# A change to a kernel

A Trainium2 kernel in Tile for eight cores. Each change is traced through the code before it is run; then its result is given, and at the end why.

## The inputs

From the reference program:

~~~python
kernel_name = 'mk_perceiver_d1_seqx_r4_3a2d67'
~~~

The reference program's inputs, by name, type and shape, before any split over the cores:

~~~text
x: bfloat16 [64, 64, 256]
ctx_1024: bfloat16 [64, 256, 256]
L0_xattn_Wq: bfloat16 [256, 256]
L0_xattn_bq: bfloat16 [256]
L0_xattn_Wk: bfloat16 [256, 256]
L0_xattn_bk: bfloat16 [256]
L0_xattn_Wv: bfloat16 [256, 256]
L0_xattn_bv: bfloat16 [256]
L0_xattn_Wo: bfloat16 [256, 256]
L0_xattn_bo: bfloat16 [256]
L0_attn_w_qkv: bfloat16 [256, 768]
L0_attn_b_qkv: bfloat16 [768]
L0_attn_w_out: bfloat16 [256, 256]
L0_attn_b_out: bfloat16 [256]
L0_ffn_w_gate: bfloat16 [1024, 256]
L0_ffn_w_up: bfloat16 [1024, 256]
L0_ffn_w_down: bfloat16 [256, 1024]
~~~

## The kernel

This version passes the check below.

~~~python
from contextlib import ExitStack
from concourse import mybir, bass
import concourse.tile as tile
from concourse.masks import make_identity
BF = mybir.dt.bfloat16
F16 = mybir.dt.float16
F32 = mybir.dt.float32
AF = mybir.ActivationFunctionType
OP = mybir.AluOpType
AX = mybir.AxisListType
PSUM = bass.MemoryType.PSUM
MAGIC = 1536.0
NEG = -1.0e38
EPS = 1e-5
CORES = [list(range(8))]
WARM = 8
DEFAULT = {"obv": "D", "fyc": "D", "fmx": "D", "h": "D", "fs": "D", "qd": "D", "kT": "D", "va": "A", "ox": "D", "yT": "D", "lnev": "D", "sqd": "D", "skd": "D", "svd": "A", "o2": "D", "wabs": "A", "wev": "D", "hi": "D"}
ORDER = """
dcon pcon warm dcon2 lnst0 lnst1 bipe lnrs0 pk01 bidv pk00 lnrs1 kT01 bip kT00@A lnxn0 pv00 bid lnxn1 lnpt0 va00
lnpt1 pv01 lnev0@A lnev1 wg1o pk11 va01 pv10 kT11 wabs q10 pv11 va10@D pk21 qd10 va11 pk20 kT21@A q00 kT20@A q11
qd00 pv30 qd11@A pk31 obv0 va30 s000 kT31@A s001 q01 e000 pv21 obv1@Q qd01 e001 s011 va21@D wps pk10 e011 wpt
s010 wg1 kT10 s201 e010 po00 obp0 e201 s101 obr0 wg1w po01 wg2o e101 xb3 wtern s100 xb0 s111 e100 pk30 xb1 nx0
pv20 e111 xb2 kT30 s110 va20 s211 e110 tx0 po10 ox0 e211 s300 po11 e300 s310 nx1 s200 e310 tx1 pw0 ox1 wtp e200
x10 pw1 st0 s311 x11 po20 e311 st1 s301 wev s210 ve0 wg2 e301 rs0 obp1 pv31 obr1 e210 po30 xn0 x1b0 va31 po21
x1b1 po31 nx2 nx3 tx2 pt0 ox2 tx3 pw2 yT0 ox3@A sk01 x12 sk00 st2 skd01@A x1b2 sq01 sq00 skd00 sqd01@A sv01
sqd00 pw3 svd01 sv00 x13 wg2w zs00 open svd00 st3 x1b3 ve1 rs1 zs01 ze00 xn1 ze01 pt1 p20 yT1 sk11 n20 sv10
skd11@A sq10 sv11 svd10 sqd10 p21 svd11 sk10 n21 t20 sq11 skd10 o20@A t21 sqd11@A o21 w20 w21 x20 zs11 x21 fst1
zs10 fyc1 frs1 ze11 fst0 fya1 frs0 ze10 fsc1 fmx1 fyc0@A p23 fyi1 fya0 p22 n23 fpt1 n22 t23 o23@A fyT1 t22 fsc0
w23 o22@A gu11 x23 fmx0@Q fyi0 fst3 fpt0 w22 sg11 gu10 fyT0 frs3 x22 fyc3 fst2 fya3 up11 frs2 fsc3 fyc2@A gu01
h11@Q fyi3 sg10 fya2 up10 fsc2 fpt3 fmx3@Q sg01 gu00 fyT3 fmx2@Q fyi2 up01 h10 am11 h01@Q gu30 sg00 am10 up00
fm1 fpt2 sg30 gu31 h00@Q fyT2 up30 hi1 am01 gu20 fs1@Q sg31 h30@Q am00 up31 ph1 fm0 sg20 gu21 h31@Q up20 hi0 hT1
ph0 am30 sg21 fs0@Q py1 h20@Q up21 hT0 am31 py0 h21@Q fin1 fm3 snd1 fin0 fs3@Q hi3@A am21 snd0 out1 am20 ph3 fm2
hi2 fs2@Q hT3 ph2 py3 hT2 py2 fin3 snd3 out0 fin2 snd2 out3 out2
"""
def input_shard_spec():
    a = ("core_a", "core_b", "hbm")
    return {
        "x": (a, None, None),
        "ctx_1024": (a, None, None),
        "L0_ffn_w_gate": (a, None),
        "L0_ffn_w_up": (a, None),
        "L0_ffn_w_down": (None, a),
    }
def kernel(tc, ins, outs):
    nc = tc.nc
    with (
        tc.tile_pool(name="cst", bufs=1) as cst,
        tc.tile_pool(name="big", bufs=1) as big,
        tc.tile_pool(name="wk", bufs=1) as wk,
        tc.tile_pool(name="psS", bufs=2, space=PSUM) as psS,
        tc.tile_pool(name="psM", bufs=4, space=PSUM) as psM,
    ):
        nc.scalar.preload_act_table_set("exp_and_others")
        x_sb = cst.tile([128, 4, 256], BF, name="x_sb")
        cT = cst.tile([128, 2, 2048], BF, name="cT")
        wT = cst.tile([128, 4, 2, 256], BF, name="wT")
        wqkv = cst.tile([128, 2, 768], BF, name="wqkv")
        wout = cst.tile([128, 2, 256], BF, name="wout")
        brow = cst.tile([4, 128], BF, name="brow")
        brow2 = cst.tile([8, 128], BF, name="brow2")
        bo_b = cst.tile([128, 2, 256], BF, name="bo_b")
        wgu = cst.tile([128, 2, 256], BF, name="wgu")
        wdn = cst.tile([128, 2, 128], BF, name="wdn")
        def rows(ap):
            return ap.rearrange("(c p) f -> p c f", p=128)
        cv = ins["ctx_1024"][:, :, :].rearrange("b t f -> (b t) f")
        xv = rows(ins["x"][:, :, :].rearrange("b t f -> (b t) f"))
        ld = nc.sync.dma_start
        def ldw(i):
            n = ["Wq", "Wk", "Wv", "Wo"][i]
            nc.sync.dma_start_transpose(out=wT[:, i], in_=ins["L0_xattn_" + n][:, :])
        def ldc(g):
            nc.sync.dma_start_transpose(out=cT[:, :, 512 * g : 512 * g + 512], in_=cv[512 * g : 512 * g + 512, :])
        lda = nc.scalar.dma_start
        ld(out=x_sb[:, 0:2], in_=xv[:, 0:2])
        def ldb(dst, n):
            lda(out=dst, in_=ins[n][:].rearrange("(c p) -> c p", p=128))
        ldb(brow[0:2, :], "L0_xattn_bq")
        ldb(brow[2:4, :], "L0_xattn_bk")
        lda(out=x_sb[:, 2:4], in_=xv[:, 2:4])
        ldb(brow2[0:2, :], "L0_xattn_bv")
        ldb(brow2[2:8, :], "L0_attn_b_qkv")
        ldw(1)
        ldc(0)
        ldw(0)
        ldw(2)
        ldc(1)
        ldc(2)
        ldw(3)
        ldc(3)
        lda(out=wgu[:, 0], in_=ins["L0_ffn_w_gate"][:, :])
        lda(out=wgu[:, 1], in_=ins["L0_ffn_w_up"][:, :])
        lda(out=wdn[:], in_=rows(ins["L0_ffn_w_down"][:, :]))
        for i, n in enumerate(["L0_xattn_bo", "L0_attn_b_out"]):
            ld(out=bo_b[:, i], in_=ins[n][:].unsqueeze(0).to_broadcast([128, 256]))
        ld(out=wqkv[:], in_=rows(ins["L0_attn_w_qkv"][:, :]))
        ld(out=wout[:], in_=rows(ins["L0_attn_w_out"][:, :]))
        mhalf = cst.tile([128, 4], F32, name="mhalf")
        nc.vector.memset(mhalf[:], -0.5)
        junk_in = cst.tile([128, 512], BF, name="junk_in")
        nc.vector.memset(junk_in[:], 1.0)
        wsum = cst.tile([128, 4], F32, name="wsum")
        nc.vector.memset(wsum[:], 0.0)
        ident = cst.tile([128, 128], BF, name="ident")
        make_identity(nc, ident[:])
        ones = cst.tile([128, 128], F32, name="ones")
        magic = cst.tile([128, 1], F32, name="magic")
        ident16 = cst.tile([128, 128], F16, name="ident16")
        mask8 = cst.tile([128, 8], F32, name="mask8")
        mask2 = cst.tile([128, 2], F32, name="mask2")
        vaug = big.tile([128, 16, 16, 17], BF, name="vaug")
        vaug2 = big.tile([128, 4, 16, 2, 17], BF, name="vaug2")
        cneg = cst.tile([128, 8, 64], BF, name="cneg")
        bias = cst.tile([128, 12], F32, name="bias")
        bmask = cst.tile([128, 4, 2], F32, name="bmask")
        orow = cst.tile([128, 2, 256], F32, name="orow")
        BQ, BK, BV, BQ2, BK2, BV2 = 0, 2, 4, 6, 8, 10
        xnT = big.tile([128, 2, 512], BF, name="xnT")
        qbd = big.tile([128, 2, 2, 512], BF, name="qbd")
        kT = big.tile([128, 2, 2048], BF, name="kT")
        rec_all = big.tile([128, 16, 8], F32, name="rec_all")
        xb = big.tile([128, 4, 256], F32, name="xb")
        x1 = big.tile([128, 4, 256], F32, name="x1")
        x1b = big.tile([128, 4, 256], F32, name="x1b")
        x2 = big.tile([128, 4, 256], F32, name="x2")
        mine = big.tile([128, 4, 256], BF, name="mine")
        wmean = cst.tile([128, 4], F32, name="wmean")
        wall = big.tile([128, 8, 6, 128], BF, name="wall")
        wparts = cst.tile([128, 8, 4], F32, name="wparts")
        wv3 = [wgu[:, 0], wgu[:, 1], wdn[:].rearrange("p c f -> p (c f)")]
        ov = outs[0][:, :, :].rearrange("b t f -> (b t) f").rearrange("(r c p) f -> c p r f", p=128, c=4)
        ops, T = {}, {}
        def op(*names):
            def deco(fn):
                for n in names:
                    key, idx = n if isinstance(n, tuple) else (n, ())
                    ops[key + "".join(map(str, idx))] = (fn, idx)
                return fn
            return deco
        def each(key, *dims):
            out = [()]
            for d in dims:
                out = [o + (k,) for o in out for k in range(d)]
            return [(key, o) for o in out]
        def psum(shape, key, dt=F32):
            T[key] = psM.tile(shape, dt, name="m" + key, tag="m")
            return T[key]
        def copy(eng, out, in_):
            if eng == "A":
                nc.scalar.copy(out, in_)
            else:
                nc.vector.tensor_copy(out, in_)
        def add_bias(eng, out, in_, col):
            if eng == "A":
                nc.scalar.activation(out, in_, AF.Identity, bias=bias[:, col : col + 1])
            else:
                nc.vector.tensor_scalar(out, in_, bias[:, col : col + 1], None, op0=OP.add)
        def q_blocks(eng, dst, src, col):
            for h in range(2):
                if eng == "A":
                    c = col if col < 2 else col - 4
                    nc.scalar.activation(
                        dst[:, h], src, AF.Identity, bias=bmask[:, c, h : h + 1], scale=mask2[:, h : h + 1]
                    )
                else:
                    nc.vector.tensor_scalar(
                        dst[:, h], src, bias[:, col : col + 1], mask2[:, h : h + 1], op0=OP.add, op1=OP.mult
                    )
        def wtile(shape, key, dt=BF, **kw):
            T[key] = wk.tile(shape, dt, name=key, **kw)
            return T[key]
        @op("dcon")
        def _(e):
            nc.vector.tensor_reduce(mask8[:], ident[:].rearrange("p (h e) -> p h e", e=16), axis=AX.X, op=OP.add)
            nc.vector.tensor_reduce(mask2[:], mask8[:].rearrange("p (j h) -> p h j", h=2), axis=AX.X, op=OP.add)
        @op("dcon2")
        def _(e):
            nc.vector.memset(ones[:], 1.0)
            nc.vector.memset(magic[:], MAGIC)
            nc.vector.tensor_copy(ident16[:], ident[:])
            nc.vector.memset(vaug[:, :, :, 16:17], 1.0)
        @op("pcon")
        def _(e):
            nc.gpsimd.memset(vaug2[:], 0.0)
            for b in range(2):
                nc.gpsimd.memset(vaug2[64 * b : 64 * b + 64, :, :, b, 16:17], 1.0)
            nc.gpsimd.memset(cneg[:], 0.0)
            for b in range(2):
                nc.gpsimd.affine_select(
                    out=cneg[64 * b : 64 * b + 64],
                    in_=cneg[64 * b : 64 * b + 64],
                    compare_op=OP.is_ge,
                    fill=NEG,
                    base=0,
                    pattern=[[0, 8], [1, 64]],
                    channel_multiplier=-1,
                )
        @op("warm")
        def _(e):
            junk_ps = psS.tile([128, 512], F32, name="junk_ps", tag="S")
            for _ in range(WARM):
                nc.tensor.matmul(junk_ps[:], ident[:], junk_in[:], start=True, stop=True)
        @op(*each("lnst", 2))
        def _(e, h):
            st, mv = wtile([128, 2, 6], f"lst{h}", F32), wtile([128, 2, 2], f"lmv{h}", F32)
            for i in range(2):
                nc.vector.bn_stats(st[:, i], x_sb[:, 2 * h + i])
            for i in range(2):
                nc.vector.bn_aggr(mv[:, i], st[:, i])
            nc.vector.tensor_scalar(wtile([128, 2], f"lve{h}", F32)[:], mv[:, :, 1], EPS, None, op0=OP.add)
        @op(*each("lnrs", 2))
        def _(e, h):
            nc.gpsimd.tensor_tensor(wtile([128, 2], f"lrs{h}", F32)[:], T[f"lve{h}"][:], mhalf[:, 0:2], op=OP.pow)
        def normal(dst, src, mv, rs):
            nc.vector.tensor_scalar(dst, src, mv, rs, op0=OP.subtract, op1=OP.mult)
        @op(*each("lnxn", 2))
        def _(e, h):
            xn = wtile([128, 2, 256], f"lxn{h}")
            for i in range(2):
                normal(xn[:, i], x_sb[:, 2 * h + i], T[f"lmv{h}"][:, i, 0:1], T[f"lrs{h}"][:, i : i + 1])
        @op(*each("lnpt", 2))
        def _(e, h):
            pt = psum([128, 2, 256], f"lpt{h}", BF)
            for i in range(2):
                for c in range(2):
                    nc.tensor.transpose(
                        pt[:, c, i * 128 : i * 128 + 128], T[f"lxn{h}"][:, i, c * 128 : c * 128 + 128], ident[:]
                    )
        @op(*each("lnev", 2))
        def _(e, h):
            copy(e, xnT[:, :, h * 256 : h * 256 + 256], T[f"lpt{h}"][:])
            if h == 1:
                nc.vector.tensor_scalar(wparts[:, 0], xnT[:, 0, 256:260], 0.0, None, op0=OP.mult)
        @op("bipe")
        def _(e):
            nc.tensor.transpose(psum([128, 4], "bi", BF)[:], brow[:], ident[0:4, 0:4])
        def masked_bias(i, c):
            nc.vector.tensor_tensor(
                bmask[:, 2 * i : 2 * i + 2],
                bias[:, c : c + 2].unsqueeze(2).to_broadcast([128, 2, 2]),
                mask2[:].unsqueeze(1).to_broadcast([128, 2, 2]),
                op=OP.mult,
            )
        @op("bidv")
        def _(e):
            nc.vector.tensor_copy(bias[:, 0:4], T["bi"][:])
            masked_bias(0, BQ)
        @op("bip")
        def _(e):
            nc.tensor.transpose(psum([128, 8], "bi2", BF)[:], brow2[:], ident[0:8, 0:8])
        @op("bid")
        def _(e):
            nc.vector.tensor_copy(bias[:, 4:12], T["bi2"][:])
            masked_bias(1, BQ2)
        @op(*each("obv", 2))
        def _(e, i):
            bv_b = wtile([128, 2, 128], f"bvb{i}")
            for hg in range(2):
                c = (BV, BV2)[i] + hg
                if e == "Q":
                    nc.gpsimd.tensor_scalar(bv_b[:, hg], ones[:], bias[:, c : c + 1], 1.0, op0=OP.mult, op1=OP.mult)
                else:
                    nc.vector.tensor_scalar(bv_b[:, hg], ones[:], bias[:, c : c + 1], None, op0=OP.mult)
        @op(*each("obp", 2))
        def _(e, i):
            pr = psum([128, 256], f"obp{i}")
            W = (wT[:, 3], wout)[i]
            for hg in range(2):
                nc.tensor.matmul(pr[:], T[f"bvb{i}"][:, hg], W[:, hg], start=hg == 0, stop=hg == 1)
        @op(*each("obr", 2))
        def _(e, i):
            nc.vector.tensor_tensor(orow[:, i], T[f"obp{i}"][:], bo_b[:, i], op=OP.add)
        @op(*each("xb", 4))
        def _(e, g):
            nc.gpsimd.tensor_tensor(xb[:, g], x_sb[:, g], orow[:, 0], op=OP.add)
        @op(*each("q", 2, 2))
        def _(e, hg, h):
            pq = psum([128, 256], f"q{hg}{h}")
            for ic in range(2):
                nc.tensor.matmul(
                    pq[:],
                    wT[:, 0, ic, hg * 128 : hg * 128 + 128],
                    xnT[:, ic, h * 256 : h * 256 + 256],
                    start=ic == 0,
                    stop=ic == 1,
                )
        @op(*each("qd", 2, 2))
        def _(e, hg, h):
            q_blocks(e, qbd[:, hg, :, h * 256 : h * 256 + 256], T[f"q{hg}{h}"][:], BQ + hg)
        @op(*each("pk", 4, 2))
        def _(e, g, hg):
            pk = psum([128, 512], f"pk{g}{hg}")
            for ic in range(2):
                nc.tensor.matmul(
                    pk[:],
                    wT[:, 1, ic, hg * 128 : hg * 128 + 128],
                    cT[:, ic, g * 512 : g * 512 + 512],
                    start=ic == 0,
                    stop=ic == 1,
                )
        @op(*each("kT", 4, 2))
        def _(e, g, hg):
            add_bias(e, kT[:, hg, g * 512 : g * 512 + 512], T[f"pk{g}{hg}"][:], BK + hg)
        @op(*each("pv", 4, 2))
        def _(e, g, b):
            pv = psum([128, 2, 256], f"pv{g}{b}")
            for kc in range(2):
                for ic in range(2):
                    c = 4 * g + 2 * b + kc
                    nc.tensor.matmul(
                        pv[:, kc], cT[:, ic, c * 128 : c * 128 + 128], wT[:, 2, ic], start=ic == 0, stop=ic == 1
                    )
        @op(*each("va", 4, 2))
        def _(e, g, b):
            c0 = 4 * g + 2 * b
            copy(e, vaug[:, c0 : c0 + 2, :, 0:16], T[f"pv{g}{b}"][:].rearrange("p k (h e) -> p k h e", e=16))
        @op(*each("s", 4, 2, 2))
        def _(e, g, b, jp):
            bb = 2 * g + b
            s = T[f"s{g}{b}{jp}"] = psS.tile([128, 2, 2, 2, 2, 64], F32, name="s", tag="S")
            for kc in range(2):
                for hg in range(2):
                    for jj in range(2):
                        r = 64 * jp + 32 * jj
                        nc.tensor.matmul(
                            s[:, jj, kc, hg],
                            kT[r : r + 32, hg, bb * 256 + kc * 128 : bb * 256 + kc * 128 + 128],
                            qbd[r : r + 32, hg, :, bb * 64 : bb * 64 + 64],
                            start=True,
                            stop=True,
                            tile_position=(r, 0),
                        )
        @op(*each("e", 4, 2, 2))
        def _(e, g, b, jp):
            ex = wtile([128, 2, 2, 2, 2, 64], f"e{g}{b}{jp}")
            nc.scalar.activation(ex[:], T[f"s{g}{b}{jp}"][:], AF.Exp, scale=0.25)
        @op(*each("po", 4, 2))
        def _(e, g, b):
            if b == 0:
                psum([128, 2, 8, 17], f"po{g}")
            for i in range(8):
                for hg in range(2):
                    for kc in range(2):
                        nc.tensor.matmul(
                            T[f"po{g}"][64 * hg : 64 * hg + 64, b, i],
                            T[f"e{g}{b}{i // 4}"][:, (i // 2) % 2, kc, hg, i % 2],
                            vaug[:, 4 * g + 2 * b + kc, 8 * hg + i],
                            start=kc == 0,
                            stop=kc == 1,
                        )
        def normalize(v, slot, key):
            on = wtile([128, 2, 8, 16], key)
            nc.vector.reciprocal(rec_all[:, slot : slot + 2], v[:, :, :, 16])
            nc.vector.tensor_tensor(
                on[:],
                v[:, :, :, 0:16],
                rec_all[:, slot : slot + 2].unsqueeze(3).to_broadcast([128, 2, 8, 16]),
                op=OP.mult,
            )
        def out_T(key, on):
            pt = psum([128, 2, 128], key, BF)
            for b in range(2):
                nc.tensor.transpose(pt[:, b], on[:, b].rearrange("p i e -> p (i e)"), ident[:])
        def out_T2(e, key, pt):
            oT = wtile([128, 2, 128], key)
            copy(e, oT[:].rearrange("p h (b q) -> p h b q", b=2), pt[:].rearrange("p b (h q) -> p h b q", h=2))
        def out_proj(key, oT, W):
            pw = psum([128, 256], key)
            for hg in range(2):
                nc.tensor.matmul(pw[:], oT[:, hg], W[:, hg], start=hg == 0, stop=hg == 1)
        @op(*each("nx", 4))
        def _(e, g):
            normalize(T[f"po{g}"][:], 2 * g, f"on{g}")
        @op(*each("tx", 4))
        def _(e, g):
            out_T(f"tx{g}", T[f"on{g}"])
        @op(*each("ox", 4))
        def _(e, g):
            out_T2(e, f"oT{g}", T[f"tx{g}"])
        @op(*each("pw", 4))
        def _(e, g):
            out_proj(f"pw{g}", T[f"oT{g}"], wT[:, 3])
        @op(*each("x1", 4))
        def _(e, g):
            nc.vector.tensor_tensor(x1[:, g], T[f"pw{g}"][:], xb[:, g], op=OP.add)
        @op(*each("x1b", 4))
        def _(e, g):
            nc.gpsimd.tensor_tensor(x1b[:, g], x1[:, g], orow[:, 1], op=OP.add)
        @op(*each("st", 4))
        def _(e, g):
            if f"bst{g // 2}" not in T:
                wtile([128, 2, 6], f"bst{g // 2}", F32)
                wtile([128, 2, 2], f"bmv{g // 2}", F32)
            st, mv = T[f"bst{g // 2}"], T[f"bmv{g // 2}"]
            nc.vector.bn_stats(st[:, g % 2], x1[:, g])
            nc.vector.bn_aggr(mv[:, g % 2], st[:, g % 2])
        @op(*each("ve", 2))
        def _(e, f):
            nc.vector.tensor_scalar(wtile([128, 2], f"bve{f}", F32)[:], T[f"bmv{f}"][:, :, 1], EPS, None, op0=OP.add)
        @op(*each("rs", 2))
        def _(e, f):
            nc.gpsimd.tensor_tensor(wtile([128, 2], f"brs{f}", F32)[:], T[f"bve{f}"][:], mhalf[:, 0:2], op=OP.pow)
        @op(*each("xn", 2))
        def _(e, f):
            xn = wtile([128, 2, 256], f"xn{f}")
            for i in range(2):
                normal(xn[:, i], x1[:, 2 * f + i], T[f"bmv{f}"][:, i, 0:1], T[f"brs{f}"][:, i : i + 1])
        @op(*each("pt", 2))
        def _(e, f):
            pt = psum([128, 2, 256], f"pt{f}", BF)
            for i in range(2):
                for c in range(2):
                    nc.tensor.transpose(
                        pt[:, c, i * 128 : i * 128 + 128], T[f"xn{f}"][:, i, c * 128 : c * 128 + 128], ident[:]
                    )
        @op(*each("yT", 2))
        def _(e, f):
            copy(e, wtile([128, 2, 256], f"yT{f}")[:], T[f"pt{f}"][:])
        def proj(key, f, c):
            p = psum([128, 256], key)
            for ic in range(2):
                nc.tensor.matmul(
                    p[:], wqkv[:, ic, c * 128 : c * 128 + 128], T[f"yT{f}"][:, ic], start=ic == 0, stop=ic == 1
                )
        @op(*each("sq", 2, 2))
        def _(e, f, hg):
            proj(f"sq{f}{hg}", f, hg)
        @op(*each("sk", 2, 2))
        def _(e, f, hg):
            proj(f"sk{f}{hg}", f, 2 + hg)
        @op(*each("sqd", 2, 2))
        def _(e, f, hg):
            q_blocks(e, wtile([128, 2, 256], f"qb{f}{hg}")[:], T[f"sq{f}{hg}"][:], BQ2 + hg)
        @op(*each("skd", 2, 2))
        def _(e, f, hg):
            add_bias(e, wtile([128, 256], f"k2{f}{hg}")[:], T[f"sk{f}{hg}"][:], BK2 + hg)
        @op(*each("sv", 2, 2))
        def _(e, f, g):
            pv = psum([128, 256], f"sv{f}{g}")
            for ic in range(2):
                nc.tensor.matmul(
                    pv[:],
                    T[f"yT{f}"][:, ic, g * 128 : g * 128 + 128],
                    wqkv[:, ic, 512:768],
                    start=ic == 0,
                    stop=ic == 1,
                )
        @op(*each("svd", 2, 2))
        def _(e, f, g):
            for b in range(2):
                r = slice(64 * b, 64 * b + 64)
                copy(e, vaug2[r, 2 * f + g, :, b, 0:16], T[f"sv{f}{g}"][r].rearrange("p (h e) -> p h e", e=16))
        @op(*each("zs", 2, 2))
        def _(e, f, jp):
            s = T[f"zs{f}{jp}"] = psS.tile([128, 2, 2, 2, 2, 64], F32, name="zs", tag="S")
            for jj in range(2):
                nc.tensor.matmul(
                    s[:, jj].rearrange("p g a h q -> p (g a h q)"),
                    ident[:],
                    cneg[:].rearrange("p h q -> p (h q)"),
                    start=True,
                    stop=False,
                    skip_group_check=True,
                )
            for g in range(2):
                for hg in range(2):
                    for b in range(2):
                        t0 = g * 128 + b * 64
                        for jj in range(2):
                            r = 64 * jp + 32 * jj
                            nc.tensor.matmul(
                                s[64 * b : 64 * b + 64, jj, g, hg],
                                T[f"k2{f}{hg}"][r : r + 32, t0 : t0 + 64],
                                T[f"qb{f}{hg}"][r : r + 32, :, t0 : t0 + 64],
                                start=False,
                                stop=True,
                                skip_group_check=True,
                                tile_position=(r, 64 * b),
                            )
        @op(*each("ze", 2, 2))
        def _(e, f, jp):
            ex = wtile([128, 2, 2, 2, 2, 64], f"ze{f}{jp}")
            nc.scalar.activation(ex[:], T[f"zs{f}{jp}"][:], AF.Exp, scale=0.25)
        @op(*each("p2", 4))
        def _(e, t):
            po = psum([128, 8, 2, 17], f"p2{t}")
            for i in range(8):
                for hg in range(2):
                    nc.tensor.matmul(
                        po[64 * hg : 64 * hg + 64, i],
                        T[f"ze{t // 2}{i // 4}"][:, (i // 2) % 2, t % 2, hg, i % 2],
                        vaug2[:, t, 8 * hg + i],
                        start=True,
                        stop=True,
                    )
        @op(*each("n2", 4))
        def _(e, t):
            normalize(T[f"p2{t}"][:].rearrange("p i b e -> p b i e"), 8 + 2 * t, f"on2{t}")
        @op(*each("t2", 4))
        def _(e, t):
            out_T(f"t2{t}", T[f"on2{t}"])
        @op(*each("o2", 4))
        def _(e, t):
            out_T2(e, f"oT2{t}", T[f"t2{t}"])
        @op(*each("w2", 4))
        def _(e, t):
            out_proj(f"w2{t}", T[f"oT2{t}"], wout)
        @op(*each("x2", 4))
        def _(e, t):
            nc.vector.tensor_tensor(x2[:, t], T[f"w2{t}"][:], x1b[:, t], op=OP.add)
        @op("wabs")
        def _(e):
            for i, v in enumerate(wv3):
                if e == "A":
                    junk = wtile([128, 256], f"junk{i}")
                    nc.scalar.activation(junk[:], v, AF.Abs, accum_out=wsum[:, i : i + 1])
                else:
                    nc.vector.tensor_reduce(
                        wsum[:, i : i + 1], v, axis=AX.X, op=OP.add, apply_absolute_value=True
                    )
        @op("wps")
        def _(e):
            nc.tensor.matmul(psum([128, 4], "wps")[:], ones[:], wsum[:], start=True, stop=True)
        @op("wpt")
        def _(e):
            nc.vector.tensor_copy(wtile([128, 4], "wpart", F32)[:], T["wps"][:])
        stack = ExitStack()
        held = {}
        def open_cc(outs_, n):
            held["cc"] = stack.enter_context(tc.collective(replica_groups=CORES, shared_outs=outs_, sems=n))
        @op("wg1o")
        def _(e):
            open_cc([wparts[:]], 1)
        @op("wg1")
        def _(e):
            cc = held["cc"]
            held["inc"] = cc.remote_dma_broadcast_einops(
                wparts[:], T["wpart"][:], remote_sem=cc.sems[0], repeat="R p c -> S p R c"
            )
        @op("wg1w")
        def _(e):
            held["cc"].wait_inc(held["cc"].sems[0], held["inc"], acquire=[wparts[:]])
            stack.close()
        @op("wtern")
        def _(e):
            winv = wtile([128, 4], "winv", F32)
            nc.vector.tensor_reduce(wmean[:], wparts[:].rearrange("p r c -> p c r"), axis=AX.X, op=OP.add)
            nc.vector.tensor_scalar(wmean[:], wmean[:], 1.0 / 262144.0, EPS, op0=OP.mult, op1=OP.max)
            nc.vector.reciprocal(winv[:], wmean[:])
            tern, tpos, tneg = (wtile([128, 6, 128], k) for k in ("tern", "tpos", "tneg"))
            for i, v in enumerate(wv3):
                for t, thr, cmp in ((tpos, 0.5, OP.is_gt), (tneg, -0.5, OP.is_lt)):
                    nc.vector.tensor_scalar(
                        t[:, 2 * i : 2 * i + 2].rearrange("p c f -> p (c f)"),
                        v,
                        winv[:, i : i + 1],
                        thr,
                        op0=OP.mult,
                        op1=cmp,
                    )
            nc.vector.tensor_tensor(tern[:], tpos[:], tneg[:], op=OP.subtract)
        @op("wtp")
        def _(e):
            pt6 = psum([128, 6, 128], "wtp", BF)
            for k in range(6):
                nc.tensor.transpose(pt6[:, k], T["tern"][:, k], ident[:])
        @op("wev")
        def _(e):
            copy(e, wtile([128, 6, 128], "wmine")[:], T["wtp"][:])
        @op("wg2o")
        def _(e):
            open_cc([wall[:]], 1)
        @op("wg2")
        def _(e):
            cc = held["cc"]
            held["inc"] = cc.remote_dma_broadcast_einops(
                wall[:], T["wmine"][:], remote_sem=cc.sems[0], repeat="R p k c -> S p R k c"
            )
        @op("wg2w")
        def _(e):
            held["cc"].wait_inc(held["cc"].sems[0], held["inc"], acquire=[wall[:]])
            stack.close()
        @op(*each("fst", 4))
        def _(e, t):
            st, mv, ve = (wtile([128, k], f"c{n}{t}", F32) for n, k in (("st", 6), ("mv", 2), ("ve", 1)))
            wtile([128, 10], f"mx{t}", F32)
            nc.vector.bn_stats(st[:], x2[:, t])
            nc.vector.bn_aggr(mv[:], st[:])
            nc.vector.tensor_scalar(ve[:], mv[:, 1:2], EPS, None, op0=OP.add)
        @op(*each("frs", 4))
        def _(e, t):
            nc.gpsimd.tensor_tensor(wtile([128, 1], f"crs{t}", F32)[:], T[f"cve{t}"][:], mhalf[:, 0:1], op=OP.pow)
        @op(*each("fyc", 4))
        def _(e, t):
            yc = wtile([128, 256], f"yc{t}", F32)
            if e == "A":
                nc.scalar.activation(yc[:], x2[:, t], AF.Identity, bias=T[f"cmv{t}"][:, 0:1], scale=-1.0)
            else:
                nc.vector.tensor_scalar(
                    yc[:], x2[:, t], T[f"cmv{t}"][:, 0:1], -1.0, op0=OP.subtract, op1=OP.mult
                )
        @op(*each("fya", 4))
        def _(e, t):
            nc.vector.tensor_reduce(
                T[f"mx{t}"][:, 0:1], T[f"yc{t}"][:], axis=AX.X, op=OP.max, apply_absolute_value=True
            )
        @op(*each("fsc", 4))
        def _(e, t):
            mx, rs = T[f"mx{t}"], T[f"crs{t}"]
            nc.vector.tensor_scalar(mx[:, 0:1], mx[:, 0:1], rs[:], EPS, op0=OP.mult, op1=OP.max)
            nc.vector.reciprocal(mx[:, 1:2], mx[:, 0:1])
            nc.vector.tensor_scalar(mx[:, 1:2], mx[:, 1:2], rs[:], -127.0, op0=OP.mult, op1=OP.mult)
        @op(*each("fyi", 4))
        def _(e, t):
            nc.vector.tensor_scalar(
                wtile([128, 256], f"yi{t}", F16)[:], T[f"yc{t}"][:], T[f"mx{t}"][:, 1:2], MAGIC, op0=OP.mult, op1=OP.add
            )
        @op(*each("fmx", 4))
        def _(e, t):
            mx = T[f"mx{t}"]
            (nc.gpsimd if e == "Q" else nc.vector).tensor_scalar(
                mx[:, 2:4], wmean[:, 0:2], mx[:, 0:1], 1.0 / 127.0, op0=OP.mult, op1=OP.mult
            )
        @op(*each("fpt", 4))
        def _(e, t):
            pt = psum([128, 2, 128], f"fpt{t}", F16)
            for c in range(2):
                nc.tensor.transpose(pt[:, c], T[f"yi{t}"][:, c * 128 : c * 128 + 128], ident16[:])
        @op(*each("fyT", 4))
        def _(e, t):
            nc.vector.tensor_scalar(
                wtile([128, 2, 128], f"fyT{t}")[:], T[f"fpt{t}"][:], MAGIC, 127.0, op0=OP.subtract, op1=OP.min
            )
        @op(*each("gu", 4, 2))
        def _(e, t, h):
            p = T[f"gu{t}{h}"] = psS.tile([128, 2, 512], F32, name="gu", tag="S")
            for m in range(2):
                for ic in range(2):
                    nc.tensor.matmul(
                        p[:, m],
                        T[f"fyT{t}"][:, ic],
                        wall[:, 4 * h : 4 * h + 4, 2 * m + ic],
                        start=ic == 0,
                        stop=ic == 1,
                    )
        @op(*each("sg", 4, 2))
        def _(e, t, h):
            sg = wtile([128, 512], f"sg{t}{h}", tag="sg", bufs=3)
            nc.scalar.activation(sg[:], T[f"gu{t}{h}"][:, 0], AF.Silu, scale=T[f"mx{t}"][:, 2:3])
        @op(*each("up", 4, 2))
        def _(e, t, h):
            nc.scalar.copy(wtile([128, 512], f"up{t}{h}", tag="up", bufs=3)[:], T[f"gu{t}{h}"][:, 1])
        @op(*each("h", 4, 2))
        def _(e, t, h):
            if f"h{t}" not in T:
                wtile([128, 1024], f"h{t}")
            (nc.gpsimd if e == "Q" else nc.vector).tensor_tensor(
                T[f"h{t}"][:, h * 512 : h * 512 + 512], T[f"up{t}{h}"][:], T[f"sg{t}{h}"][:], op=OP.mult
            )
        @op(*each("am", 4, 2))
        def _(e, t, h):
            nc.vector.tensor_reduce(
                T[f"mx{t}"][:, 7 + h : 8 + h],
                T[f"h{t}"][:, h * 512 : h * 512 + 512],
                axis=AX.X,
                op=OP.max,
                apply_absolute_value=True,
            )
        @op(*each("fm", 4))
        def _(e, t):
            mx = T[f"mx{t}"]
            nc.vector.tensor_tensor(mx[:, 7:8], mx[:, 7:8], mx[:, 8:9], op=OP.max)
            nc.vector.tensor_scalar(mx[:, 4:5], mx[:, 7:8], mx[:, 3:4], EPS, op0=OP.mult, op1=OP.max)
            nc.vector.reciprocal(mx[:, 5:6], mx[:, 4:5])
            nc.vector.tensor_scalar(mx[:, 5:6], mx[:, 5:6], mx[:, 3:4], 127.0, op0=OP.mult, op1=OP.mult)
        @op(*each("hi", 4))
        def _(e, t):
            hi, h, sc = wtile([128, 1024], f"hi{t}", F16, tag="hi", bufs=2), T[f"h{t}"], T[f"mx{t}"][:, 5:6]
            if e == "A":
                nc.scalar.activation(hi[:], h[:], AF.Identity, bias=magic[:], scale=sc)
            else:
                nc.vector.tensor_scalar(hi[:], h[:], sc, MAGIC, op0=OP.mult, op1=OP.add)
        @op(*each("ph", 4))
        def _(e, t):
            pth = psum([128, 8, 128], f"ph{t}", F16)
            for c in range(8):
                nc.tensor.transpose(pth[:, c], T[f"hi{t}"][:, c * 128 : c * 128 + 128], ident16[:])
        @op(*each("hT", 4))
        def _(e, t):
            hT = wtile([128, 8, 128], f"hT{t}", tag="hT", bufs=2)
            nc.vector.tensor_scalar(hT[:], T[f"ph{t}"][:], MAGIC, 127.0, op0=OP.subtract, op1=OP.min)
        @op(*each("py", 4))
        def _(e, t):
            py = psum([128, 256], f"py{t}")
            for c in range(8):
                nc.tensor.matmul(
                    py[:],
                    T[f"hT{t}"][:, c],
                    wall[:, c, 4:6].rearrange("p k c -> p (k c)"),
                    start=c == 0,
                    stop=c == 7,
                )
        @op(*each("fs", 4))
        def _(e, t):
            mx = T[f"mx{t}"]
            (nc.gpsimd if e == "Q" else nc.vector).tensor_scalar(
                mx[:, 6:7], wmean[:, 2:3], mx[:, 4:5], 1.0 / 127.0, op0=OP.mult, op1=OP.mult
            )
        @op(*each("fin", 4))
        def _(e, t):
            mx = T[f"mx{t}"]
            nc.vector.scalar_tensor_tensor(
                mine[:, t], T[f"py{t}"][:], mx[:, 6:7], x2[:, t], op0=OP.mult, op1=OP.add
            )
        ev = [big.tile([128, 8, 256], BF, name=f"every{t}") for t in range(4)]
        sent = {}
        @op("open")
        def _(e):
            open_cc([v[:] for v in ev], 4)
        @op(*each("snd", 4))
        def _(e, t):
            cc = held["cc"]
            sent[t] = cc.remote_dma_broadcast_einops(
                ev[t][:], mine[:, t], remote_sem=cc.sems[t], repeat="R p f -> S p R f"
            )
        @op(*each("out", 4))
        def _(e, t):
            held["cc"].wait_inc(held["cc"].sems[t], sent[t], acquire=[ev[t][:]])
            nc.sync.dma_start(out=ov[t], in_=ev[t][:])
        ET = mybir.EngineType
        with tc.manual_schedule(engines={ET.PE, ET.Activation, ET.DVE, ET.Pool}), stack:
            for o in ORDER.split():
                key, _, eng = o.partition("@")
                fn, idx = ops[key]
                fn(eng or DEFAULT.get(key.rstrip("0123456789")), *idx)
~~~

## The check

Each version is built for the chip and then run in the instruction-level simulator with its race detector on. The run must end, and the outputs must be finite and agree with the reference within bounds. A version can fail by a data race, a semaphore race, a deadlock, NaN or inf, wrong values, a read of memory that it has not written, or a refusal by the build. The simulator fills memory that was never written with NaN and refuses most reads of bytes that still belong to an earlier tile. Tile gives a tile its slot at its first write; tiles of one tag take their slots in the order in which the code first writes them, while other ready work may be reordered; a deadlock over slots is found when the kernel is built. The race detector takes semaphore waits and drains, with what follows from them, as order. Queue order serves between TensorE's matmuls and transposes, except in the row-tile case below; on another engine it does not order a compute instruction's write after an earlier compute instruction's read, whatever the distance. It also counts as data races, when nothing orders them, two engines on one PSUM bank and 32-partition quadrant, reads included; two matmuls from different row tiles of one tiling mode into one bank and quadrant; and two Pool instructions in which different Q7 cores both read or both write the same 16 partitions, the cores being counted from each operand's start partition. A wait on an engine's compute instruction covers its earlier compute instructions. Most reads of SBUF or PSUM bytes last written under another tensor's name are refused, padding included.

## Change 1, to the kernel above

~~~diff
--- before.py
+++ after.py
@@ -12,6 +12,7 @@
 MAGIC = 1536.0
 NEG = -1.0e38
 EPS = 1e-5
+SAFE_LO, SAFE_HI = 2.0**-60, 2.0**60
 CORES = [list(range(8))]
 WARM = 8
 DEFAULT = {"obv": "D", "fyc": "D", "fmx": "D", "h": "D", "fs": "D", "qd": "D", "kT": "D", "va": "A", "ox": "D", "yT": "D", "lnev": "D", "sqd": "D", "skd": "D", "svd": "A", "o2": "D", "wabs": "A", "wev": "D", "hi": "D"}
@@ -25,12 +26,12 @@
 x1b1 po31 nx2 nx3 tx2 pt0 ox2 tx3 pw2 yT0 ox3@A sk01 x12 sk00 st2 skd01@A x1b2 sq01 sq00 skd00 sqd01@A sv01
 sqd00 pw3 svd01 sv00 x13 wg2w zs00 open svd00 st3 x1b3 ve1 rs1 zs01 ze00 xn1 ze01 pt1 p20 yT1 sk11 n20 sv10
 skd11@A sq10 sv11 svd10 sqd10 p21 svd11 sk10 n21 t20 sq11 skd10 o20@A t21 sqd11@A o21 w20 w21 x20 zs11 x21 fst1
-zs10 fyc1 frs1 ze11 fst0 fya1 frs0 ze10 fsc1 fmx1 fyc0@A p23 fyi1 fya0 p22 n23 fpt1 n22 t23 o23@A fyT1 t22 fsc0
-w23 o22@A gu11 x23 fmx0@Q fyi0 fst3 fpt0 w22 sg11 gu10 fyT0 frs3 x22 fyc3 fst2 fya3 up11 frs2 fsc3 fyc2@A gu01
-h11@Q fyi3 sg10 fya2 up10 fsc2 fpt3 fmx3@Q sg01 gu00 fyT3 fmx2@Q fyi2 up01 h10 am11 h01@Q gu30 sg00 am10 up00
-fm1 fpt2 sg30 gu31 h00@Q fyT2 up30 hi1 am01 gu20 fs1@Q sg31 h30@Q am00 up31 ph1 fm0 sg20 gu21 h31@Q up20 hi0 hT1
-ph0 am30 sg21 fs0@Q py1 h20@Q up21 hT0 am31 py0 h21@Q fin1 fm3 snd1 fin0 fs3@Q hi3@A am21 snd0 out1 am20 ph3 fm2
-hi2 fs2@Q hT3 ph2 py3 hT2 py2 fin3 snd3 out0 fin2 snd2 out3 out2
+zs10 fyc1 frs1 ze11 fst0 fya1 frs0 ze10 fsc1 fmx1 fyc0@A p23 fyi1 fya0 p22 n23 fpt1 n22 ck t23 o23@A fyT1 t22
+fsc0 w23 o22@A gu11 x23 fmx0@Q fyi0 fst3 fpt0 w22 sg11 gu10 fyT0 frs3 x22 fyc3 fst2 fya3 up11 frs2 fsc3 fyc2@A
+gu01 h11@Q fyi3 sg10 fya2 up10 fsc2 fpt3 fmx3@Q sg01 gu00 fyT3 fmx2@Q fyi2 up01 h10 am11 h01@Q gu30 sg00 am10
+up00 fm1 fpt2 sg30 gu31 h00@Q fyT2 up30 hi1 am01 gu20 fs1@Q sg31 h30@Q am00 up31 ph1 fm0 sg20 gu21 h31@Q up20
+hi0 hT1 ph0 am30 sg21 fs0@Q py1 h20@Q up21 hT0 am31 py0 h21@Q fin1 fm3 cka cks snd1 fin0 fs3@Q hi3@A am21 snd0
+out1 am20 ph3 fm2 hi2 fs2@Q hT3 ph2 py3 hT2 py2 fin3 snd3 out0 fin2 snd2 out3 out2 ckw ckp ckf
 """
 def input_shard_spec():
     a = ("core_a", "core_b", "hbm")
@@ -713,23 +714,152 @@
                 mine[:, t], T[f"py{t}"][:], mx[:, 6:7], x2[:, t], op0=OP.mult, op1=OP.add
             )
         ev = [big.tile([128, 8, 256], BF, name=f"every{t}") for t in range(4)]
+        counts = cst.tile([128, 8, 4], F32, name="counts")
         sent = {}
         @op("open")
         def _(e):
-            open_cc([v[:] for v in ev], 4)
-        @op(*each("snd", 4))
-        def _(e, t):
+            open_cc([v[:] for v in ev] + [counts[:]], 5)
+        def send(t):
             cc = held["cc"]
             sent[t] = cc.remote_dma_broadcast_einops(
                 ev[t][:], mine[:, t], remote_sem=cc.sems[t], repeat="R p f -> S p R f"
             )
-        @op(*each("out", 4))
-        def _(e, t):
+        def store(t):
             held["cc"].wait_inc(held["cc"].sems[t], sent[t], acquire=[ev[t][:]])
             nc.sync.dma_start(out=ov[t], in_=ev[t][:])
+        @op(*each("snd", 4))
+        def _(e, t):
+            send(t)
+        @op(*each("out", 4))
+        def _(e, t):
+            store(t)
+        flag = cst.tile([128, 1], mybir.dt.int32, name="flag")
+        @op("ck")
+        def _(e):
+            r = rec_all[:].rearrange("p a b -> p (a b)")
+            cl, ok = wtile([128, 128], "ckc", F32), wtile([128, 128], "cko", F32)
+            nc.gpsimd.tensor_scalar(cl[:], r, SAFE_LO, SAFE_HI, op0=OP.max, op1=OP.min)
+            nc.gpsimd.tensor_tensor(ok[:], cl[:], r, op=OP.subtract)
+        @op("cka")
+        def _(e):
+            n = wtile([128, 4], "ckn", F32)
+            nc.vector.tensor_copy(n[:], wsum[:])
+            nc.scalar.activation(wtile([128, 128], "ckj")[:], T["cko"][:], AF.Abs, accum_out=n[:, 0:1])
+        @op("cks")
+        def _(e):
+            cc = held["cc"]
+            held["n"] = cc.remote_dma_broadcast_einops(
+                counts[:], T["ckn"][:], remote_sem=cc.sems[4], repeat="R p c -> S p R c"
+            )
+        @op("ckw")
+        def _(e):
+            held["cc"].wait_inc(held["cc"].sems[4], held["n"], acquire=[counts[:]])
+        @op("ckp")
+        def _(e):
+            nc.tensor.matmul(psum([128, 8], "ckp")[:], ones[:], counts[:, :, 0], start=True, stop=True)
+        @op("ckf")
+        def _(e):
+            n = wtile([128, 1], "cks", F32)
+            nc.vector.tensor_reduce(n[:], T["ckp"][:], axis=AX.X, op=OP.add)
+            nc.vector.tensor_scalar(flag[:], n[:], 0.0, None, op0=OP.is_le)
         ET = mybir.EngineType
         with tc.manual_schedule(engines={ET.PE, ET.Activation, ET.DVE, ET.Pool}), stack:
             for o in ORDER.split():
                 key, _, eng = o.partition("@")
                 fn, idx = ops[key]
                 fn(eng or DEFAULT.get(key.rstrip("0123456789")), *idx)
+        def run(*keys):
+            for key in keys:
+                fn, idx = ops[key]
+                fn(DEFAULT.get(key.rstrip("0123456789")), *idx)
+        def exp_rows(src, dst, tag):
+            mx = wtile([128, 2], f"smx{tag}", F32)
+            nc.vector.tensor_reduce(mx[:, 0:1], src, axis=AX.X, op=OP.max)
+            nc.vector.tensor_scalar(mx[:, 1:2], mx[:, 0:1], -0.25, None, op0=OP.mult)
+            nc.scalar.activation(dst, src, AF.Exp, bias=mx[:, 1:2], scale=0.25)
+        def safe_cross(g, b, jp):
+            bb = 2 * g + b
+            ex = wtile([128, 2, 2, 2, 2, 64], f"e{g}{b}{jp}")
+            for jj in range(2):
+                r = 64 * jp + 32 * jj
+                for hg in range(2):
+                    s = psS.tile([128, 256], F32, name="sx", tag="S")
+                    nc.tensor.matmul(
+                        s[:],
+                        qbd[r : r + 32, hg, :, bb * 64 : bb * 64 + 64],
+                        kT[r : r + 32, hg, bb * 256 : bb * 256 + 256],
+                        start=True,
+                        stop=True,
+                        tile_position=(r, 0),
+                    )
+                    p = wtile([128, 256], "sp")
+                    exp_rows(s[:], p[:], "x")
+                    pt = psum([128, 2, 128], "sxt", BF)
+                    for kc in range(2):
+                        nc.tensor.transpose(pt[:, kc], p[:, kc * 128 : kc * 128 + 128], ident[:])
+                    nc.vector.tensor_copy(ex[:, jj, :, hg].rearrange("p k h q -> p k (h q)"), pt[:])
+        def safe_self(f, jp, cq):
+            ex = wtile([128, 2, 2, 2, 2, 64], f"ze{f}{jp}")
+            for jj in range(2):
+                r = 64 * jp + 32 * jj
+                for g in range(2):
+                    for hg in range(2):
+                        p = wtile([128, 2, 64], "spz")
+                        for b in range(2):
+                            t0 = g * 128 + b * 64
+                            s = psS.tile([128, 64], F32, name="sz", tag="S")
+                            nc.tensor.matmul(
+                                s[:],
+                                T[f"qb{f}{hg}"][r : r + 32, :, t0 : t0 + 64],
+                                T[f"k2{f}{hg}"][r : r + 32, t0 : t0 + 64],
+                                start=True,
+                                stop=True,
+                                tile_position=(r, 0),
+                            )
+                            m = wtile([128, 64], "szm", F32)
+                            nc.vector.tensor_tensor(m[:], s[:], cq[:], op=OP.add)
+                            exp_rows(m[:], p[:, b], "z")
+                        pt = psum([128, 128], "szt", BF)
+                        nc.tensor.transpose(pt[:], p[:].rearrange("p b k -> p (b k)"), ident[:])
+                        nc.vector.tensor_copy(ex[:, jj, g, hg].rearrange("p h q -> p (h q)"), pt[:])
+        safe = nc.values_load(flag[0:1, 0:1])
+        with tc.If(safe < 1):
+            cq = wtile([128, 64], "cq", F32)
+            nc.gpsimd.memset(cq[:], 0.0)
+            for h in range(2):
+                nc.gpsimd.affine_select(
+                    out=cq[64 * h : 64 * h + 64],
+                    in_=cq[64 * h : 64 * h + 64],
+                    compare_op=OP.is_ge,
+                    fill=NEG,
+                    base=0,
+                    pattern=[[-1, 64]],
+                    channel_multiplier=1,
+                )
+            for g in range(4):
+                for b in range(2):
+                    for jp in range(2):
+                        safe_cross(g, b, jp)
+                    run(f"po{g}{b}")
+                run(f"nx{g}", f"tx{g}", f"ox{g}", f"pw{g}", f"x1{g}", f"x1b{g}", f"st{g}")
+            for f in range(2):
+                run(f"ve{f}", f"rs{f}", f"xn{f}", f"pt{f}", f"yT{f}")
+                for h in range(2):
+                    run(f"sq{f}{h}", f"sqd{f}{h}", f"sk{f}{h}", f"skd{f}{h}", f"sv{f}{h}", f"svd{f}{h}")
+                for jp in range(2):
+                    safe_self(f, jp, cq)
+                for t in (2 * f, 2 * f + 1):
+                    run(f"p2{t}", f"n2{t}", f"t2{t}", f"o2{t}", f"w2{t}", f"x2{t}")
+            for t in range(4):
+                for k in ("fst", "frs", "fyc", "fya", "fsc", "fyi", "fmx", "fpt", "fyT"):
+                    run(f"{k}{t}")
+                for h in range(2):
+                    run(f"gu{t}{h}", f"sg{t}{h}", f"up{t}{h}", f"h{t}{h}", f"am{t}{h}")
+                for k in ("fm", "hi", "ph", "hT", "py", "fs", "fin"):
+                    run(f"{k}{t}")
+            with tc.collective(replica_groups=CORES, shared_outs=[v[:] for v in ev], sems=4) as cc:
+                held["cc"] = cc
+                for t in range(4):
+                    send(t)
+                for t in range(4):
+                    store(t)
~~~

### Trace

1. Hunks in order.
 - `SAFE_LO, SAFE_HI`: two Python constants.
 - ORDER: `ck` after `n22`, `cka cks` before `snd1`, `ckw ckp ckf` at the end. The rest is only rewrapped.
 - `counts` [128,8,4] F32 and `flag` [128,1] int32 in `cst`. `open` now lists `counts` as a fifth shared output and asks for 5 semaphores. `snd`/`out` bodies move into `send`/`store`.
 - `ck` on Pool (tiles `ckc`, `cko`), `cka` on DVE and ACT (`ckn`, `ckj`), `cks` broadcast, `ckw` wait, `ckp` matmul (tag `m`), `ckf` on DVE (`cks` tile, `flag`).
 - After the manual schedule: `values_load`, then `tc.If(safe < 1)` with a max-subtracted recomputation and a second collective over `ev`.

2. `ck` reads all of `rec_all` [128,16,8]. Is every slot written first? `nx{g}` writes slots 2g and 2g+1, so 0 to 7. `n2{t}` writes 8+2t and 9+2t, so 8 to 15. ORDER has `nx0` to `nx3`, `n20`, `n21`, `n23`, `n22`, then `ck`. Complete, under the same tensor name.

3. `ck` operands: the two Pool instructions use SBUF only, start at partition 0, and are [128,128] F32. The second reads `cl`, written by the first. Each Q7 core meets its own 16 partitions, and Tile supplies the wait. `cl` is `min(max(r, 2^-60), 2^60)`, so for an r inside the range `cl - r` is exactly 0. A cross reciprocal is one over a sum of 256 exponentials, which moderate scores leave far inside the range. The causal row q=0 sums one exponential; also inside.

4. `cka`: `tensor_copy(n, wsum)` fills four columns, then ACT writes `accum_out=n[:, 0:1]`. Does the sum replace column 0 or add to it? If it replaced, column 0 would be 0. If it added, column 0 would hold the positive weight sum, the flag would be 0 and the branch would run. The printed use, `wsum` zeroed before `accum_out`, fits both; the Trainium skill calls it an accumulator output fed by the instruction's sum. Replacement is the plainer reading, and the branch must be judged anyway. DVE write then ACT write is a tracked write-after-write. Columns 1 to 3 come from `wsum`, whose column 3 was memset. The DMA reads no unwritten byte.
 The activation table for `Abs`: the ScalarE page of the Trainium skill lists abs among functions in every set, so it is valid next to Silu.

5. `cks`: `ckn` [128,4] goes to `counts` by `R p c -> S p R c`, the same shapes as `wpart` into `wparts`. Semaphore index 4 of 5 is distinct from `sems[t]`, t=0..3. `ckw` waits on `sems[4]` with `held["n"]`, and acquires `counts`. No other increment goes to that semaphore.
 Could the order hang? All cores issue `cks`, `snd1`, `snd0`, `snd3`, `snd2`. `out1` waits only for `snd1`, `out0` for `snd0`, and `ckw` follows every send. `cka` needs only `cko`, `wsum` and its engines. No send stands behind a wait that requires a later send.

6. `ckp`: lhsT `ones` F32 [128,128], rhs `counts[:, :, 0]` F32 [128,8] with step 4, output [128,8] F32 in one bank, tag `m`. It is the last `m` tile in ORDER, after `py2`, whose reader `fin2` also comes earlier. A slot comes free. `counts` bytes come from all eight ranks through the acquired wait. The stack closes only after `ckf`.
 `ckf`: DVE reduces PSUM to [128,1], then `is_le` 0.0 into int32, giving 1. Every row holds the total over partitions and ranks of nonnegative values, so all cores reach the same branch decision. `flag[0:1, 0:1]` was written by `ckf` before `values_load`.

7. Space, per partition, rounded to 32 bytes. Old `cst` 27040. `big` 75008: vaug 8704, vaug2 4352, xnT 2048, qbd 4096, kT 8192, rec_all 512, four F32 tensors 16384, mine 2048, wall 12288, `ev` 16384. `wk` about 102336, of which the `e` and `ze` tiles are 40960 and `h`, `hi`, `hT` 16384. Sum 204384. New: counts 128, flag 32, ckc 512, cko 512, ckn 32, ckj 256, cks 32, two smx 64, sp 512, spz 256, szm 256, cq 256: 2848. Total 207232 against about 208 KiB. It fits by about 5,600 bytes. PSUM: `sx` and `sz` fit inside the 4 KiB S slot, and `sxt`, `szt`, `ckp` inside one bank; 2×2+4 stays 8 banks.

8. Tile reuse in the branch. `wtile` names repeat (`e000`, `ze00`, `qb00`, `mx0`), each a new tile on a tag whose old tile has had its last reader. `st` and `h` test `not in T`, so they rewrite the old `bst`, `bmv`, `h` tiles. Was their slot given away? No other tile is created on those tags, so their bytes remain theirs. `po{g}` is made at b=0 and kept while `safe_cross(g,1,·)` takes `sxt` slots from the other three `m` buffers. `sp` and `spz` have one buffer each, and their transposes read them before the next trip. No slot cycle.
 Inputs kept from outside, `qbd`, `kT`, `vaug`, `xb`, `orow`, `wall`, `wmean`, are never rewritten in between.

9. Layout in the branch. `safe_cross`, first trip: lhsT `qbd[0:32, 0, :, 0:64]` is 2×64 = 128 columns, rhs `kT[0:32, 0, 0:256]`, out [128,256], `tile_position=(0,0)`. Last trip: r=96, bb=7, keys 1792 to 2047. Two separate PSUM tiles serve two row tiles, so no bank is shared live. The softmax rows are (h q); the transpose puts keys on partitions and (h q) in `ex[:, jj, kc, hg]`, whose h and q strides 64 and 1 merge. That is what `po` indexes.
 `safe_self`: rows (h q), columns k for b=0,1, and after transposition partition 64b+k. The mask keeps q−k ≥ 0, the transpose of `cneg`. `vaug2` zeros separate b. Consistent.
 Is a stationary operand with two free dims accepted? No printed matmul has one; moving operands do. An access pattern with several later dims along the partition is ordinary by the SBUF page of the Trainium skill. No printed line refuses it.

10. The second collective stands inside `tc.If`. All cores agree on the branch by step 6, so it cannot be entered by some only. How the builder treats a collective in a branch is not printed. If the branch were taken, `send` writes `ev` after the earlier `store` reads, which Tile tracks on the same tiles.

11. Weighing. No certain fault was found. Remaining doubts are builder acceptance: the two-dim stationary operand and the collective within the conditional. The riskiest new access is the read of `counts` by `ckp`, closed by `wait_inc(held["cc"].sems[4], held["n"], acquire=[counts[:]])`. On ordinary inputs the flag should be 1, the branch should be skipped and the outputs stay those of the earlier path. The forecast is a pass.

Verdict before the run: it passes the check (chance of passing: 68 in 100).

### Result

The version was refused by the build.

~~~text
AssertionError: matmul: the stationary operand (lhsT) lowers to [[2048, 32], [512, 2], [1, 64]], which must be a [K, M] pattern with exactly one free dimension (got 3 dims including the partition dim); slice or rearrange lhsT so its free dims merge (the compiler back end: "RHS AP can only have one free dimension")
~~~

## Trying a fix

The message refuses a matmul whose `lhsT` has two free dims. `qbd` is [128, 2, 2, 512], so its row is 2048 elements; `qbd[r : r + 32, hg, :, bb * 64 : bb * 64 + 64]` gives [2048, 32], [512, 2], [1, 64]. The dims cannot merge, because the second head starts 512 elements on, not 64. The line in `safe_cross` that puts this slice first set it off; step 9 asked the question and let it pass. `safe_self` has the same slip: `qb` tiles are [128, 2, 256], so its operand is [512, 32], [256, 2], [1, 64]. Each stationary operand needs one free dim. One matmul per head supplies it, with 64 columns written to partitions 64h to 64h+63, as `zs` already does with `tile_position=(r, 64 * b)`. A packed copy would also serve, but costs a tile.

~~~diff
--- before.py
+++ after.py
@@ -785,12 +785,13 @@
                 for hg in range(2):
                     s = psS.tile([128, 256], F32, name="sx", tag="S")
-                    nc.tensor.matmul(
-                        s[:],
-                        qbd[r : r + 32, hg, :, bb * 64 : bb * 64 + 64],
-                        kT[r : r + 32, hg, bb * 256 : bb * 256 + 256],
-                        start=True,
-                        stop=True,
-                        tile_position=(r, 0),
-                    )
+                    for h in range(2):
+                        nc.tensor.matmul(
+                            s[64 * h : 64 * h + 64],
+                            qbd[r : r + 32, hg, h, bb * 64 : bb * 64 + 64],
+                            kT[r : r + 32, hg, bb * 256 : bb * 256 + 256],
+                            start=True,
+                            stop=True,
+                            tile_position=(r, 64 * h),
+                        )
                     p = wtile([128, 256], "sp")
                     exp_rows(s[:], p[:], "x")
@@ -809,12 +810,13 @@
                             t0 = g * 128 + b * 64
                             s = psS.tile([128, 64], F32, name="sz", tag="S")
-                            nc.tensor.matmul(
-                                s[:],
-                                T[f"qb{f}{hg}"][r : r + 32, :, t0 : t0 + 64],
-                                T[f"k2{f}{hg}"][r : r + 32, t0 : t0 + 64],
-                                start=True,
-                                stop=True,
-                                tile_position=(r, 0),
-                            )
+                            for h in range(2):
+                                nc.tensor.matmul(
+                                    s[64 * h : 64 * h + 64],
+                                    T[f"qb{f}{hg}"][r : r + 32, h, t0 : t0 + 64],
+                                    T[f"k2{f}{hg}"][r : r + 32, t0 : t0 + 64],
+                                    start=True,
+                                    stop=True,
+                                    tile_position=(r, 64 * h),
+                                )
                             m = wtile([128, 64], "szm", F32)
                             nc.vector.tensor_tensor(m[:], s[:], cq[:], op=OP.add)
~~~

Every stationary slice is now 32 partitions by 64 adjacent columns, and rows stay in (h q) order. The two matmuls of one tile share a row tile and write different quadrants, so neither clears the other's bits. No tile or byte is added. The build stopped at the first matmul of the branch, so later faults may have been hidden: slots of tag `m` while `po` is held, or the collective inside `tc.If`. Those doubts weigh most. Chance of passing: 66 in 100.

The patched version passed the check.

The run confirms that the build takes both operands and, with the rest unchanged, the collective in `tc.If`; the patched version was not run on a chip. The patch cures the fault for the check and gives up only the single matmul per tile: each score tile now takes two. "Every stationary slice" fits the two mended matmuls but not every matmul of the kernel, since `po` uses 128 partitions. Neither hunk was tested alone, and the result does not show whether the arm was executed.

## Why change 1 failed

The rule that decides the case comes from the message: lhsT must be a [K, M] pattern with exactly one free dimension. Before the change the `s` op used the same slice of `qbd`, but as the moving operand, with a plain slice of `kT` stationary. `zs` likewise kept `k2` stationary and `qb` moving. The branch exchanged the two, so the split h and q dims met the rule for the first time.

On a chip. The build refuses this version, so no program exists and nothing reaches a chip.

The trace in hindsight. Step 9 went wrong. It asked "Is a stationary operand with two free dims accepted?" and closed with "No printed line refuses it." It leaned on the SBUF page, whose passage on later dims lists TensorE's stationary operand among its measured reads. That passage settles where a later step lands, not what this build accepts as lhsT, and the step took a lack of any refusal as permission. It had itself noted that no printed matmul has such an lhsT. Step 11 then kept this only as a remaining doubt.

Step 5 is also loose: `wait_inc` executes nothing by default and holds no engine; this core's later accesses of the acquired buffers wait for the count. The waits that its deadlock reasoning counts are therefore those of the `out` stores and of `ckp`, not of `wait_inc` itself. Its conclusion that nothing hangs stands, since the patched version keeps the same order and passed. The second doubt of step 11, the collective inside `tc.If`, is also in the patched version and was accepted. The recount of step 7's `cst`, `big`, `wk` and new-tile sums agrees.

To carry over. When a change swaps the operands of a matmul, lower the new lhsT slice to steps and counts: its free dims must merge into one, so an outer step must equal the inner count times the inner step.
